# A change to a kernel

A Trainium2 kernel in Tile for eight cores. Each change is traced through the code before it is run; then its result is given, and at the end why.

## The inputs

From the reference program:

~~~python
kernel_name = 'mk_decoder_preln_d1_seqx_r8_2789e7'
~~~

The reference program's inputs, by name, type and shape, before any split over the cores:

~~~text
x: bfloat16 [32, 56, 128]
ctx_1024: bfloat16 [32, 1500, 128]
L0_attn_Wq: bfloat16 [128, 128]
L0_attn_Wk: bfloat16 [128, 128]
L0_attn_Wv: bfloat16 [128, 128]
L0_attn_Wo: bfloat16 [128, 128]
L0_xattn_wq: bfloat16 [128, 128]
L0_xattn_bq: bfloat16 [128]
L0_xattn_wk: bfloat16 [128, 128]
L0_xattn_bk: bfloat16 [128]
L0_xattn_wv: bfloat16 [128, 128]
L0_xattn_bv: bfloat16 [128]
L0_xattn_wo: bfloat16 [128, 128]
L0_xattn_bo: bfloat16 [128]
L0_ffn_w_router: bfloat16 [8, 128]
L0_ffn_w_gate: bfloat16 [256, 128]
L0_ffn_w_down: bfloat16 [8, 128, 256]
~~~

## The kernel

This version passes the check below. Parts that the changes do not touch are left out, as marked.

~~~python
import numpy as np
import ml_dtypes
import concourse.bass as bass
from concourse import mybir
F32 = mybir.dt.float32
BF16 = mybir.dt.bfloat16
F16 = mybir.dt.float16
ALU = mybir.AluOpType
AF = mybir.ActivationFunctionType
AX = mybir.AxisListType
ENG = mybir.EngineType
D = 128
H = 16
T = 56
S = 1500
NB = 4
KT = 12
# ... lines 18 to 20 left out
TAIL = 160
SHIFT = 7.0
W4 = 2 * H * T
CH = [(i * 256, min(256, S - i * 256)) for i in range(6)]
# ... lines 25 to 27 left out
def _xpos(length):
    base = (np.arange(0, 8, 2, dtype=np.float32) + np.float32(3.2)) / np.float32(11.2)
    min_pos = -length // 2
    max_pos = length + min_pos
    power = np.arange(min_pos, max_pos, dtype=np.float32) / np.float32(128)
    scale = base[None, :].astype(np.float64) ** power[:, None].astype(np.float64)
    inv_freq = 1.0 / 10000.0 ** (np.arange(4, dtype=np.float64) / 4)
    ang = np.arange(length, dtype=np.float64)[:, None] * inv_freq[None, :]
    return np.sin(ang), np.cos(ang), scale
def _tables():
    p = np.arange(128)
    pair = (p % 8) // 2
    sin, cos, scale = _xpos(S)
    kc = (cos / scale).T[pair] / GAMMA
    ks = (sin / scale).T[pair] / GAMMA
    ktab = np.stack([kc, ks], axis=1).astype(np.float32)
    sin, cos, scale = _xpos(T)
    f = GAMMA * 8.0 ** -0.5
    qc = (cos * scale).T[pair] * f
    qs = (sin * scale).T[pair] * f
    m4 = ((p[:, None] // 8) % 4 == np.arange(4)[None, :]).astype(np.float64)
    qtab = np.stack([m4[:, :, None] * qc[:, None, :], m4[:, :, None] * qs[:, None, :]], axis=1)
    qtab = qtab.astype(np.float32)
    eye = np.eye(128)
    rot = np.zeros((128, 128))
    for i in range(64):
# ... lines 54 to 61 stand in the diff
    m4s = m4 / np.sqrt(8.0)
    odd = (p // 8) % 2
    hsel = np.stack([odd == 0, odd == 1], axis=1).astype(np.float32)
    sh = np.full((128, 1), -SHIFT)
    ffc = np.concatenate([eye, m32, valid, m4s, hsel, sh], axis=1).astype(np.float32)
    rank = np.zeros((8, 8), np.float32)
    for r in range(8):
        rank[r, :r] = 1.0
    return ktab, qtab, bfc, ffc, rank
def kernel(tc, ins, outs):
    nc = tc.nc
    x, ctx, out = ins["x"], ins["ctx_1024"], outs[0]
    ktab_d, qtab_d, bfc_d, ffc_d, rank_d = [
        nc.inline_tensor(a, name="const_%d" % i) for i, a in enumerate(_tables())
    ]
    with (
        tc.sbuf_pool(name="const", bufs=1) as cp,
        tc.sbuf_pool(name="work", bufs=2) as wp,
        tc.psum_pool(name="psum", bufs=1) as pp,
    ):
        def small():
            return pp.tile([128, 512], F32, name="mm", tag="mm", bufs=1)
        def obank():
            return pp.tile([128, 512], F32, name="ob", tag="ob", bufs=1)
        nc.scalar.preload_act_table_set("natural_log_exp_and_others")
        xt = cp.tile([128, 2, D], BF16, name="xt")
        epsc = cp.tile([128, 1], F32, name="epsc")
        xf = x.rearrange("b t d -> (b t) d")
        nc.vector.memset(epsc[:], EPS)
# ... lines 91 to 104 stand in the diff
        wdn = cp.tile([128, 8, 256], BF16, name="wdn")
        rankw = cp.tile([128, 8], F32, name="rankw")
        def ctx_load(i):
            nc.sync.dma_start_transpose(out=ctxT[:, cuts[i]:cuts[i + 1]], in_=cflat[cuts[i]:cuts[i + 1], :])
        with tc.manual_schedule(engines={ENG.SP, ENG.Pool}):
# ... lines 110 to 133 stand in the diff
            pid = nc.sync.partition_id()
            nc.sync.dma_start(out=rankw[:], in_=rank_d[bass.ds(pid, 1), :].broadcast_to((128, 8)))
        e32 = ffc[:, 0:128]
        m32 = ffc[:, 128:130]
        valid = ffc[:, 130:131]
        m4s = ffc[:, 131:135]
        hsel = ffc[:, 135:137]
        shift = ffc[:, 137:138]
        ebf = bfc[:, 0:128]
        erot = bfc[:, 0:256]
# ... lines 144 to 163 stand in the diff
        AT = [cp.tile([128, 2, 128], F16, name="at%d" % i) for i in range(2)]
# ... lines 165 to 180 stand in the diff
            nc.vector.bn_stats(st[:], src)
# ... lines 182 to 188 stand in the diff
            A = wp.tile([112, n, 128], F16, name="A" + nm)
            nc.vector.tensor_tensor(
# ... lines 191 to 196 stand in the diff
        def fin_tr(ob, A, n, at):
            tp = ob[:, 272:272 + 112 * n]
            for i in range(n):
                nc.tensor.matmul(tp[:, 112 * i:112 * (i + 1)], lhsT=A[:, i, :], rhs=ebf[0:112, 0:112], start=True, stop=True)
            nc.vector.tensor_copy(at[:, 0:n, 0:112], tp.rearrange("p (n c) -> p n c", n=n))
        def fin_wo(ob, n, at, w, b0):
# ... lines 203 to 218 stand in the diff
        def vproj_chunk(b, q, alloc):
            ps = alloc()
            for j in range(4):
                k0 = b * S + key0(q * 4 + j)
                nc.tensor.matmul(ps[:, j * 128:(j + 1) * 128], lhsT=ctxT[:, k0:k0 + 128], rhs=xw[:, 4, :], start=True, stop=True)
            nc.scalar.copy(vaug[b][:, q * 4:q * 4 + 4, :, 0:16], ps[:].rearrange("p (j a c) -> p j a c", j=4, a=8))
# ... lines 225 to 230 stand in the diff
                M2[b % 2][:],
                tp[:, 0:112].unsqueeze(1).broadcast_to((128, 2, 112)),
                m32[:].unsqueeze(2).broadcast_to((128, 2, 112)),
                ALU.mult,
            )
        def standin_mm(b, g, ps):
            q = qbd[b][:].rearrange("p a t -> p (a t)")
            for j in range(2):
                nc.tensor.matmul(
                    ps[0:112, j * TAIL:(j + 1) * TAIL],
                    lhsT=q[32 * g:32 * g + 32, j * 112:(j + 1) * 112],
                    rhs=kT[32 * g:32 * g + 32, b, S - TAIL:S],
                    start=True, stop=True,
                )
        def standin_piece(b, g):
# ... lines 246 to 387 stand in the diff
        wgT = cp.tile([128, 2, 128], BF16, name="wgT")
        wdT = cp.tile([128, 2, 8, 128], BF16, name="wdT")
        def moe_weights(k):
            ps = small()
            if k == 0:
                nc.tensor.matmul(ps[:, 256:264], lhsT=wrn[:], rhs=ebf[0:8, 0:8], start=True, stop=True)
                for c in range(2):
                    nc.tensor.matmul(ps[:, c * 128:(c + 1) * 128], lhsT=wgn[:, c, :], rhs=ebf, start=True, stop=True)
                nc.vector.tensor_copy(wrT[:], ps[:, 256:264])
                nc.vector.tensor_copy(wgT[:].rearrange("p a b -> p (a b)"), ps[:, 0:256])
            else:
                c, eh = (k - 1) // 2, (k - 1) % 2
                for e in range(4):
                    nc.tensor.matmul(ps[:, e * 128:(e + 1) * 128], lhsT=wdn[:, eh * 4 + e, c * 128:(c + 1) * 128], rhs=ebf, start=True, stop=True)
                nc.vector.tensor_copy(wdT[:, c, eh * 4:eh * 4 + 4, :].rearrange("p a b -> p (a b)"), ps[:])
# ... lines 403 to 407 left out
        U = cp.tile([128, 2, 2, D], F32, name="U")
        lim = cp.tile([128, 2, 8], F32, name="lim")
        xn2 = cp.tile([128, 2, D], F32, name="xn2")
        x32 = cp.tile([128, 2, 128], F32, name="x32")
        x16 = cp.tile([128, 2, 128], F16, name="x16")
# ... lines 413 to 415 left out
        def moe_in(i):
            layernorm(xres[:, i, :], xn2[:, i, :], "c")
        def moe_t(i):
            ps = small()
            nc.tensor.transpose(ps[:, 0:128], xn2[:, i, :], e32)
            nc.vector.tensor_copy(x32[:, i, :], ps[:, 0:128])
            nc.vector.tensor_copy(x16[:, i, :], ps[:, 0:128])
        def moe_route(i, alloc):
            ps = alloc()
            nc.tensor.matmul(ps[:, 0:8], lhsT=x32[:, i, :], rhs=wrT[:], start=True, stop=True)
            nc.vector.tensor_copy(lg[:, i, :], ps[:, 0:8])
            nc.vector.max(m8[:, i, :], lg[:, i, :])
            nc.vector.tensor_scalar(mask[:, i, :], lg[:, i, :], m8[:, i, 1:2], valid, ALU.is_ge, ALU.mult)
        def moe_hid(i, alloc):
            ps = alloc()
            for c in range(2):
                nc.tensor.matmul(ps[:, c * 128:(c + 1) * 128], lhsT=wgT[:, c, :], rhs=x16[:, i, :], start=True, stop=True)
            th = wp.tile([128, 256], F32, name="th")
            nc.scalar.activation(th[:], ps[:, 0:256], AF.Exp, scale=-1.0)
            nc.scalar.activation(th[:], th[:], AF.Ln, bias=1.0)
            nc.scalar.activation(th[:], th[:], AF.Exp, scale=-1.0)
            nc.vector.tensor_tensor(hid[:, i, :], th[:], ps[:, 0:256], ALU.mult)
        def moe_gate(i):
            for j in range(2):
                nc.gpsimd.tensor_scalar(oh[:, i, j, :], lg[:, i, :], m8[:, i, j:j + 1], None, ALU.is_equal)
            nm = wp.tile([128, 1], F32, name="nm")
            nc.gpsimd.tensor_scalar(nm[:], m8[:, i, 0:1], -1.0, None, ALU.mult)
            ex = wp.tile([128, 8], F32, name="ex")
            nc.scalar.activation(ex[:], lg[:, i, :], AF.Exp, bias=nm[:], accum_out=sume[:, i:i + 1])
            nc.scalar.activation(g12[:, i, :], m8[:, i, 0:2], AF.Exp, bias=nm[:])
            nc.gpsimd.tensor_tensor(og[:, i, :, :], oh[:, i, :, :], g12[:, i, :].unsqueeze(2).broadcast_to((128, 2, 8)), ALU.mult)
# ... lines 447 to 449 left out
        def select(i, n, ps):
            for e in range(4 * n, 4 * n + 4):
                y = ps[:, (e % 4) * 128:(e % 4 + 1) * 128]
                for j in range(2):
                    if e == 0:
                        nc.vector.tensor_scalar_mul(U[:, i, j, :], y, oh[:, i, j, 0:1])
                    else:
                        nc.vector.scalar_tensor_tensor(U[:, i, j, :], y, oh[:, i, j, e:e + 1], U[:, i, j, :], ALU.mult, ALU.add)
        def moe_down(i, n):
            ps = small()
            down_mm(i, n, ps[:])
            select(i, n, ps[:])
        with tc.psum_pool(name="main", bufs=1, reuse_waits="tile") as mp:
            def big():
                return mp.tile([128, 2, 512], F32, name="sc", tag="sc", bufs=3)
            def scores(n):
                b, jp = n // 6, n % 6
                sl = [big(), big()]
                q = qbd[b][:].rearrange("p a t -> p (a t)")
# ... lines 469 to 481 stand in the diff
            obs = {}
            def pvmm(n):
                b, jp = n // 6, n % 6
                if jp == 0:
                    obs[b] = obank()
                op = obs[b]
# ... lines 488 to 495 stand in the diff
                fin_wo(obs[b], 1, AT[b % 2], 1, b)
                po = 64 * (b % 2)
                nc.vector.tensor_tensor(xres[po:po + 64, b // 2, :], xres[po:po + 64, b // 2, :], obs[b][po:po + 64, 0:128], ALU.add)
            def prep(b):
                P = []
                K = lambda c: P.append(lambda: kproj_chunk(b, c))
                K(5)
                K(0)
                for g in range(4):
                    P.append(lambda g=g: standin_piece(b, g))
                    if g == 1:
                        K(1)
                P.append(lambda: m2_build(b))
# ... lines 509 to 550 stand in the diff
            pc_ = obank()
            nc.tensor.matmul(pc_[:, 16:24], lhsT=ones, rhs=mask[:, 0, :], start=True, stop=False)
            nc.tensor.matmul(pc_[:, 16:24], lhsT=ones, rhs=mask[:, 1, :], start=False, stop=True)
            tot = cp.tile([128, 8], F32, name="tot")
# ... lines 555 to 557 left out
            with tc.collective(replica_groups=groups, shared_outs=[every[:]], sems=1) as cc:
                inc = cc.remote_dma_broadcast_einops(every[:], tot[:], remote_sem=cc.sems[0], repeat="R p f -> S p R f")
                cc.wait_inc(cc.sems[0], inc, acquire=[every[:]])
            moe_hid(1, lambda: big()[:, 0, :])
            moe_gate(1)
            pc2 = small()
# ... lines 564 to 566 left out
            nc.vector.tensor_scalar(lim[:].rearrange("p a b -> p (a b)"), pc2[:, 0:16], -1.0, CAP, ALU.mult, ALU.add)
# ... lines 568 to 573 left out
            nc.gpsimd.tensor_scalar(se[:], sume[:], 1e-6, None, ALU.mult)
            ew = wp.tile([128, 8, 8], F32, name="ew")
            nc.vector.tensor_tensor(ew[:], every[:], rankw[:].unsqueeze(2).broadcast_to((128, 8, 8)), ALU.mult)
            off = wp.tile([128, 8], F32, name="off")
            nc.vector.tensor_reduce(off[:], ew[:].rearrange("p r e -> p e r"), AX.X, ALU.add)
            keep = wp.tile([128, 2, 8], F32, name="keep")
            nc.vector.tensor_tensor(keep[:], lim[:], off[:].unsqueeze(1).broadcast_to((128, 2, 8)), ALU.is_ge)
            kk = wp.tile([128, 2, 2, 8], F32, name="kk")
            nc.vector.tensor_tensor(kk[:], og[:], keep[:].unsqueeze(2).broadcast_to((128, 2, 2, 8)), ALU.mult)
            kd = wp.tile([128, 2, 2], F32, name="kd")
            nc.vector.tensor_reduce(kd[:], kk[:], AX.X, ALU.add)
            sg = wp.tile([128, 2], F32, name="sg")
            nc.vector.tensor_tensor(sg[:], kd[:, :, 0], kd[:, :, 1], ALU.add)
            nc.vector.tensor_tensor(sg[:], sg[:], se[:], ALU.add)
            nc.vector.reciprocal(sg[:], sg[:])
            nc.vector.tensor_tensor(kd[:], kd[:], sg[:].unsqueeze(2).broadcast_to((128, 2, 2)), ALU.mult)
            ob = cp.tile([128, 2, D], BF16, name="ob_out")
# ... lines 591 to 596 left out
            with tc.collective(replica_groups=groups, shared_outs=[oall[:]], sems=1) as cc:
                inc = cc.remote_dma_broadcast_einops(oall[:], obf, remote_sem=cc.sems[0], repeat="R p f -> S p R f")
                cc.wait_inc(cc.sems[0], inc, acquire=[oall[:]])
            dst = out.rearrange("(r i b) t d -> b t (r i) d", r=8, i=2, b=2)
            for b2, eng in ((0, nc.sync), (1, nc.scalar)):
                eng.dma_start(out=dst[b2], in_=oall[64 * b2:64 * b2 + T, :, :].rearrange("p r (i d) -> p (r i) d", i=2))
~~~

## The check

Each version is built for the chip and then run in the instruction-level simulator with its race detector on. The run must end, and the outputs must be finite and agree with the reference within bounds. A version can fail by a data race, a semaphore race, a deadlock, NaN or inf, wrong values, a read of memory that it has not written, or a refusal by the build. The simulator fills memory that was never written with NaN and refuses most reads of bytes that still belong to an earlier tile. Tile gives a tile its slot at its first write; tiles of one tag take their slots in the order in which the code first writes them, while other ready work may be reordered; a deadlock over slots is found when the kernel is built.

## Change 1, to the kernel above

~~~diff
--- before.py
+++ after.py
@@ -54,8 +54,8 @@
         rot[2 * i, 2 * i + 1] = -1.0
         rot[2 * i + 1, 2 * i] = 1.0
     tri = (p[:, None] <= p[None, :]).astype(np.float64)
-    cneg = np.where(np.arange(128)[:, None] <= np.arange(T)[None, :], 0.0, -30000.0)
-    cneg = np.tile(cneg, (1, 8))
+    cneg = np.where((p % 64)[:, None] <= np.arange(T)[None, :], 0.0, -30000.0)
+    cneg = np.tile(cneg, (1, 4))
     bfc = np.concatenate([eye, rot.T, tri, np.ones((128, 128)), cneg], axis=1).astype(ml_dtypes.bfloat16)
     m32 = np.stack([p % 32 == 0, p % 32 == 1], axis=1).astype(np.float32)
     valid = ((p % 64) < 56).astype(np.float32)[:, None]
@@ -91,14 +91,15 @@
         nc.vector.memset(xt[96:128, 1, :], 0.0)
         wn = cp.tile([128, 8, D], BF16, name="wn")
         names = ["L0_attn_Wq", "L0_attn_Wk", "L0_attn_Wv", "L0_attn_Wo", "L0_xattn_wq", "L0_xattn_wk", "L0_xattn_wv", "L0_xattn_wo"]
-        bfc = cp.tile([128, 512 + 8 * T], BF16, name="bfc")
+        bfc = cp.tile([128, 512 + 4 * T], BF16, name="bfc")
         ffc = cp.tile([128, 138], F32, name="ffc")
         ctxT = cp.tile([128, NB * S], BF16, name="ctxT")
         cflat = ctx.rearrange("b s d -> (b s) d")
         cuts = [0, 1504, 3008, 4512, 6000]
         ktab = cp.tile([128, 2, S], F32, name="ktab")
         qtab = cp.tile([128, 2, 4, T], F32, name="qtab")
-        bcol = cp.tile([128, 3], BF16, name="bcol")
+        bcol = cp.tile([128, 4], BF16, name="bcol")
+        nc.vector.memset(bcol[:, 3:4], 0.0)
         brow = cp.tile([1, D], BF16, name="brow")
         wrn = cp.tile([8, D], BF16, name="wrn")
         wgn = cp.tile([128, 2, D], BF16, name="wgn")
@@ -110,24 +111,27 @@
             nc.sync.dma_start(out=xt[0:64, 0, :], in_=xf[0:64, :])
             nc.scalar.dma_start(out=xt[64:128, 0, :], in_=xf[56:120, :])
             nc.scalar.dma_start(out=bfc[:, 0:256], in_=bfc_d[:, 0:256])
-            for i in (0, 1, 2):
+            nc.sync.dma_start(out=bfc[:, 256:], in_=bfc_d[:, 256:])
+            for i in (0, 1, 2, 5):
                 nc.gpsimd.dma_start(out=wn[:, i, :], in_=ins[names[i]][:, :])
-            nc.sync.dma_start(out=bfc[:, 256:], in_=bfc_d[:, 256:])
+            nc.gpsimd.dma_start(out=bcol[:, 1:2], in_=ins["L0_xattn_bk"].rearrange("(p o) -> p o", o=1))
             nc.scalar.dma_start(out=ffc[:], in_=ffc_d[:, :])
+            nc.scalar.dma_start(out=xt[0:64, 1, :], in_=xf[112:176, :])
             ctx_load(0)
-            nc.scalar.dma_start(out=ktab[:, :, 1280:S], in_=ktab_d[:, :, 1280:S])
-            for i in (5, 6, 3, 7, 4):
+            nc.sync.dma_start(out=xt[64:120, 1, :], in_=xf[168:224, :])
+            nc.sync.dma_start(out=ktab[:, :, 1280:S], in_=ktab_d[:, :, 1280:S])
+            for i in (6, 3, 7, 4):
                 nc.gpsimd.dma_start(out=wn[:, i, :], in_=ins[names[i]][:, :])
-            for i, k in enumerate(["L0_xattn_bq", "L0_xattn_bk", "L0_xattn_bv"]):
-                nc.gpsimd.dma_start(out=bcol[:, i:i + 1], in_=ins[k].rearrange("(p o) -> p o", o=1))
+            nc.gpsimd.dma_start(out=bcol[:, 0:1], in_=ins["L0_xattn_bq"].rearrange("(p o) -> p o", o=1))
+            nc.gpsimd.dma_start(out=bcol[:, 2:3], in_=ins["L0_xattn_bv"].rearrange("(p o) -> p o", o=1))
             nc.gpsimd.dma_start(out=brow[:], in_=ins["L0_xattn_bo"].rearrange("(o p) -> o p", o=1))
-            nc.sync.dma_start(out=xt[0:64, 1, :], in_=xf[112:176, :])
-            nc.sync.dma_start(out=xt[64:120, 1, :], in_=xf[168:224, :])
-            nc.sync.dma_start(out=ktab[:, :, 0:512], in_=ktab_d[:, :, 0:512])
+            nc.sync.dma_start(out=ktab[:, :, 0:256], in_=ktab_d[:, :, 0:256])
             nc.sync.dma_start(out=qtab[:], in_=qtab_d[:, :, :, :])
-            nc.sync.dma_start(out=ktab[:, :, 512:1280], in_=ktab_d[:, :, 512:1280])
-            for i in range(1, 4):
-                ctx_load(i)
+            ctx_load(1)
+            nc.sync.dma_start(out=ktab[:, :, 256:768], in_=ktab_d[:, :, 256:768])
+            ctx_load(2)
+            ctx_load(3)
+            nc.sync.dma_start(out=ktab[:, :, 768:1280], in_=ktab_d[:, :, 768:1280])
             nc.sync.dma_start(out=wrn[:], in_=ins["L0_ffn_w_router"][:, :])
             nc.sync.dma_start(out=wgn[:], in_=ins["L0_ffn_w_gate"].rearrange("(c p) d -> p c d", p=128))
             nc.sync.dma_start(out=wdn[:], in_=ins["L0_ffn_w_down"].rearrange("e p h -> p e h"))
@@ -144,20 +148,22 @@
         rotT = bfc[:, 128:256]
         tri = bfc[:, 256:384]
         ones = bfc[:, 384:512]
-        cneg = bfc[:, 512:512 + 8 * T]
+        cneg = bfc[:, 512:736]
         wT = cp.tile([128, 3, D], BF16, name="wT")
-        wos = cp.tile([128, 2, 2, D], BF16, name="wos")
+        wos = [[cp.tile([128, D], BF16, name="wos%d%d" % (w, h)) for h in range(2)] for w in range(2)]
         xw = cp.tile([128, 5, D], BF16, name="xw")
         woT = cp.tile([128, D], BF16, name="woT")
-        bias = cp.tile([128, 8], F32, name="bias")
+        biasq = cp.tile([128, 2], F32, name="biasq")
+        biask = cp.tile([128, 2], F32, name="biask")
         bvb = cp.tile([128, D], BF16, name="bvb")
         cbias = cp.tile([128, D], F32, name="cbias")
         kT = cp.tile([128, NB, S], F16, name="kT")
         vaug = [cp.tile([128, KT, 8, 17], F16, name="vaug%d" % b) for b in range(NB)]
-        vself = cp.tile([128, NB, 8, 17], F16, name="vself")
-        NPT = 4
-        PT = [cp.tile([128, W4 + 16], BF16, name="pt%d" % i) for i in range(NPT)]
-        PS = [cp.tile([128, W4 + 16], F16, name="ps%d" % i) for i in range(2)]
+        vself = [cp.tile([128, 8, 17], F16, name="vself%d" % i) for i in range(2)]
+        NPT = 5
+        HW = W4 // 2
+        PT = [[cp.tile([128, HW + 16], BF16, name="pt%d_%d" % (i, h)) for h in range(2)] for i in range(NPT)]
+        PS = [[cp.tile([128, HW // 2 + 16], F16, name="ps%d_%d" % (i, h)) for h in range(2)] for i in range(2)]
         mx = [cp.tile([112, 4, 32], BF16, name="mx%d" % i) for i in range(2)]
         M2 = [cp.tile([128, 2, 112], BF16, name="m2_%d" % i) for i in range(2)]
         qbd = [cp.tile([128, 4, T], F16, name="qbd%d" % b) for b in range(NB)]
@@ -165,16 +171,21 @@
         xres = cp.tile([128, 2, D], F32, name="xres")
         rself = cp.tile([112, NB, 8], F32, name="rself")
         rx = cp.tile([112, NB, 8], F32, name="rx")
-        nc.vector.memset(vself[:, :, :, 16:17], 1.0)
-        for t in PS + PT:
-            nc.vector.memset(t[:, W4:], 0.0)
+        for t in vself:
+            nc.vector.memset(t[:, :, 16:17], 1.0)
+        for t in PS:
+            for h in range(2):
+                nc.vector.memset(t[h][:, HW // 2:], 0.0)
+        for t in PT:
+            for h in range(2):
+                nc.vector.memset(t[h][:, HW:], 0.0)
         for t in AT:
             nc.vector.memset(t[:], 0.0)
         for t in mx:
             nc.vector.memset(t[:], 0.0)
         for t in vaug:
             nc.vector.memset(t[:, :, :, 16:17], 1.0)
-        def layernorm(src, dst, nm):
+        def ln_stats(src, nm):
             st = wp.tile([128, 6], F32, name="st" + nm)
             mv = wp.tile([128, 2], F32, name="mv" + nm)
             rs = wp.tile([128, 1], F32, name="rs" + nm)
@@ -182,7 +193,11 @@
             nc.vector.bn_aggr(mv[:], st[:])
             nc.scalar.activation(rs[:], mv[:, 1:2], AF.Ln, bias=epsc[:])
             nc.scalar.activation(rs[:], rs[:], AF.Exp, scale=-0.5)
-            nc.vector.tensor_scalar(dst, src, mv[:, 0:1], rs[:], ALU.subtract, ALU.mult)
+            return mv, rs
+        def ln_apply(src, dst, mr):
+            nc.vector.tensor_scalar(dst, src, mr[0][:, 0:1], mr[1][:], ALU.subtract, ALU.mult)
+        def layernorm(src, dst, nm):
+            ln_apply(src, dst, ln_stats(src, nm))
         def fin_norm(ob, n, rec, nm):
             op = ob[:, 0:136 * n].rearrange("p (n a c) -> p n a c", n=n, a=8)
             nc.vector.reciprocal(rec, op[0:112, :, :, 16])
@@ -191,6 +206,18 @@
                 A[:].rearrange("p n (a c) -> p n a c", a=8),
                 op[0:112, :, :, 0:16],
                 rec.unsqueeze(3).broadcast_to((112, n, 8, 16)),
+                ALU.mult,
+            )
+            return A
+        def self_norm(op2, i):
+            op = op2[:, :, 0:136].rearrange("p n (a c) -> p n a c", a=8)
+            rec = rself[:, 2 * i:2 * i + 2, :]
+            nc.vector.reciprocal(rec, op[0:112, :, :, 16])
+            A = wp.tile([112, 2, 128], F16, name="As")
+            nc.vector.tensor_tensor(
+                A[:].rearrange("p n (a c) -> p n a c", a=8),
+                op[0:112, :, :, 0:16],
+                rec.unsqueeze(3).broadcast_to((112, 2, 8, 16)),
                 ALU.mult,
             )
             return A
@@ -203,16 +230,18 @@
             for i in range(n):
                 po = 64 * ((b0 + i) % 2)
                 for h2 in range(2):
-                    nc.tensor.matmul(ob[po:po + 64, 0:128], lhsT=at[:, i, 56 * h2:56 * h2 + 64], rhs=wos[:, w, h2, :], start=(h2 == 0), stop=(h2 == 1))
+                    nc.tensor.matmul(ob[po:po + 64, 0:128], lhsT=at[:, i, 56 * h2:56 * h2 + 64], rhs=wos[w][h2][:], start=(h2 == 0), stop=(h2 == 1))
+        made = set()
         def kproj_chunk(b, c):
+            made.add((b, c))
             c0, n = CH[c]
             ps = small()
             nc.tensor.matmul(ps[:, 0:n], lhsT=xw[:, 2, :], rhs=ctxT[:, b * S + c0:b * S + c0 + n], start=True, stop=True)
             nc.tensor.matmul(ps[:, 256:256 + n], lhsT=xw[:, 3, :], rhs=ctxT[:, b * S + c0:b * S + c0 + n], start=True, stop=True)
-            t1 = wp.tile([128, 256], F32, name="kt1")
-            t2 = wp.tile([128, 256], F32, name="kt2")
-            nc.vector.scalar_tensor_tensor(t1[:, 0:n], ps[:, 0:n], bias[:, 1:2], ktab[:, 0, c0:c0 + n], ALU.add, ALU.mult)
-            nc.vector.scalar_tensor_tensor(t2[:, 0:n], ps[:, 256:256 + n], bias[:, 5:6], ktab[:, 1, c0:c0 + n], ALU.add, ALU.mult)
+            t1 = wp.tile([128, 256], F32, name="kt1", bufs=4)
+            t2 = wp.tile([128, 256], F32, name="kt2", bufs=4)
+            nc.vector.scalar_tensor_tensor(t1[:, 0:n], ps[:, 0:n], biask[:, 0:1], ktab[:, 0, c0:c0 + n], ALU.add, ALU.mult)
+            nc.vector.scalar_tensor_tensor(t2[:, 0:n], ps[:, 256:256 + n], biask[:, 1:2], ktab[:, 1, c0:c0 + n], ALU.add, ALU.mult)
             nc.gpsimd.tensor_tensor(kT[:, b, c0:c0 + n], t1[:, 0:n], t2[:, 0:n], ALU.add)
         def key0(kt):
             return kt * 128 if kt < KT - 1 else S - 128
@@ -225,6 +254,7 @@
             if q == 2:
                 nc.gpsimd.memset(vaug[b][0:36, KT - 1, :, :], 0.0)
         def m2_build(b):
+            made.add((b, "m"))
             tp = small()
             nc.tensor.matmul(tp[:, 0:112], lhsT=mx[b % 2][:].rearrange("p a b -> p (a b)"), rhs=ebf[0:112, 0:112], start=True, stop=True)
             nc.vector.tensor_tensor(
@@ -246,142 +276,152 @@
             ps = small()
             standin_mm(b, g, ps[:])
             nc.vector.tensor_reduce(mx[b % 2][:, g, 0:2], ps[0:112, 0:2 * TAIL].rearrange("p (j s) -> p j s", j=2), AX.X, ALU.max, negate=True)
-        with tc.psum_pool(name="pro", bufs=1) as pro:
+        xn = cp.tile([128, 2, D], F16, name="xn")
+        xnT = [cp.tile([128, 128], F16, name="xnT%d" % i) for i in range(2)]
+        skT = [cp.tile([128, 128], F16, name="skT%d" % i) for i in range(2)]
+        sq = [cp.tile([128, 2, 4, T], F16, name="sq%d" % i) for i in range(2)]
+        xnq = cp.tile([128, 2, D], F16, name="xnq")
+        xqT = [cp.tile([128, 128], F16, name="xqT%d" % i) for i in range(2)]
+        def self_t(i, ps):
+            nc.tensor.matmul(ps[:, 0:128], lhsT=xn[:, i, :], rhs=ebf, start=True, stop=True)
+            nc.vector.tensor_copy(xnT[i][:], ps[:, 0:128])
+        def self_qkv(i, ps):
+            nc.tensor.matmul(ps[:, 0:128], lhsT=wT[:, 0, :], rhs=xnT[i][:], start=True, stop=True)
+            nc.tensor.matmul(ps[:, 128:256], lhsT=wT[:, 1, :], rhs=xnT[i][:], start=True, stop=True)
+            nc.tensor.matmul(ps[:, 256:384], lhsT=xnT[i][:], rhs=wT[:, 2, :], start=True, stop=True)
+            nc.vector.tensor_tensor(
+                sq[i][:],
+                ps[:, 0:128].rearrange("p (b t) -> p b t", b=2)[:, :, 0:T].unsqueeze(2).broadcast_to((128, 2, 4, T)),
+                m4s.unsqueeze(1).unsqueeze(3).broadcast_to((128, 2, 4, T)),
+                ALU.mult,
+            )
+            nc.scalar.copy(skT[i][:], ps[:, 128:256])
+            nc.scalar.copy(vself[i][:, :, 0:16], ps[:, 256:384].rearrange("p (a c) -> p a c", a=8))
+        def self_mask(pss):
+            for g in range(4):
+                nc.tensor.matmul(pss[g // 2][:, g % 2, 0:224], lhsT=ebf, rhs=cneg, start=True, stop=False, skip_group_check=True)
+        def self_scores(i, pss):
+            for bb in range(2):
+                for g in range(4):
+                    nc.tensor.matmul(
+                        pss[g // 2][64 * bb:64 * bb + 64, g % 2, 0:224],
+                        lhsT=skT[i][32 * g:32 * g + 32, 64 * bb:64 * bb + 64],
+                        rhs=sq[i][32 * g:32 * g + 32, bb, :, :].rearrange("p a b -> p (a b)"),
+                        start=False, stop=True, skip_group_check=True,
+                    )
+            for hf in range(2):
+                nc.scalar.activation(
+                    PS[i][hf][:, 0:448].rearrange("p (g c) -> p g c", g=2),
+                    pss[hf][:, :, 0:224],
+                    AF.Exp, bias=shift,
+                )
+        def self_pv(i, bb, op):
+            r = slice(64 * bb, 64 * bb + 64)
+            for hp in range(8):
+                c0 = (hp % 4) * 112
+                nc.tensor.matmul(op[:, hp * 17:hp * 17 + 17], lhsT=PS[i][hp // 4][r, c0:c0 + 128], rhs=vself[i][r, hp, :], start=True, stop=True)
+        def self_res(i, ob):
+            nc.vector.tensor_tensor(xres[:, i, :], xt[:, i, :], ob[:, 0:128], ALU.add)
+        def cross_t(i, ps):
+            nc.tensor.matmul(ps[:, 0:128], lhsT=xnq[:, i, :], rhs=ebf, start=True, stop=True)
+            nc.vector.tensor_copy(xqT[i][:], ps[:, 0:128])
+        def cross_mm(i, ps):
+            nc.tensor.matmul(ps[:, 0:128], lhsT=xw[:, 0, :], rhs=xqT[i][:], start=True, stop=True)
+            nc.tensor.matmul(ps[:, 128:256], lhsT=xw[:, 1, :], rhs=xqT[i][:], start=True, stop=True)
+        def cross_rot(b, ps, eng):
+            bb = b % 2
+            t1 = wp.tile([128, 4, T], F32, name="qt1")
+            t2 = wp.tile([128, 4, T], F32, name="qt2")
+            for j, t in enumerate((t1, t2)):
+                src = ps[:, j * 128 + bb * 64:j * 128 + bb * 64 + T].unsqueeze(1).broadcast_to((128, 4, T))
+                nc.vector.scalar_tensor_tensor(t[:], src, biasq[:, j:j + 1], qtab[:, j, :, :], ALU.add, ALU.mult)
+            eng.tensor_tensor(qbd[b][:], t1[:], t2[:], ALU.add)
+        ALLE = {ENG.PE, ENG.Activation, ENG.DVE, ENG.Pool}
+        with tc.psum_pool(name="pro", bufs=1) as pro, tc.manual_schedule(engines=ALLE):
             def c2():
                 return pro.tile([128, 2, 512], F32, name="c2", tag="c2", bufs=2)
             def fl():
                 return pro.tile([128, 512], F32, name="fl", tag="fl", bufs=2)
-            xn = cp.tile([128, 2, D], F16, name="xn")
-            xnT = cp.tile([128, 256], F16, name="xnT")
-            skT = cp.tile([128, 256], F16, name="skT")
-            sq = cp.tile([128, NB, 4, T], F16, name="sq")
-            xnq = cp.tile([128, 2, D], F16, name="xnq")
-            xqT = cp.tile([128, 256], F16, name="xqT")
-            def self_w():
-                ps = fl()
-                for i in range(3):
-                    nc.tensor.matmul(ps[:, i * 128:(i + 1) * 128], lhsT=wn[:, i, :], rhs=ebf, start=True, stop=True)
-                nc.vector.tensor_copy(wT[:].rearrange("p a b -> p (a b)"), ps[:, 0:384])
-            def self_qkv(i):
-                ps = fl()
-                for j, l in ((0, 128 * i), ):
-                    nc.tensor.matmul(ps[:, 0:128], lhsT=xn[:, i, :], rhs=ebf, start=True, stop=True)
-                nc.vector.tensor_copy(xnT[:, i * 128:(i + 1) * 128], ps[:, 0:128])
-                ps = fl()
-                xs = xnT[:, i * 128:(i + 1) * 128]
-                nc.tensor.matmul(ps[:, 0:128], lhsT=wT[:, 0, :], rhs=xs, start=True, stop=True)
-                nc.tensor.matmul(ps[:, 128:256], lhsT=wT[:, 1, :], rhs=xs, start=True, stop=True)
-                for bb in range(2):
-                    nc.tensor.matmul(ps[0:T, 256 + bb * 128:384 + bb * 128], lhsT=xs[:, bb * 64:bb * 64 + T], rhs=wT[:, 2, :], start=True, stop=True)
-                nc.vector.tensor_tensor(
-                    sq[:, 2 * i:2 * i + 2, :, :],
-                    ps[:, 0:128].rearrange("p (b t) -> p b t", b=2)[:, :, 0:T].unsqueeze(2).broadcast_to((128, 2, 4, T)),
-                    m4s.unsqueeze(1).unsqueeze(3).broadcast_to((128, 2, 4, T)),
-                    ALU.mult,
-                )
-                nc.scalar.copy(skT[:, i * 128:(i + 1) * 128], ps[:, 128:256])
-                nc.scalar.copy(vself[0:T, 2 * i:2 * i + 2, :, 0:16], ps[0:T, 256:512].rearrange("p (b a c) -> p b a c", b=2, a=8))
-            def self_mask():
-                pss = [c2(), c2()]
-                for g in range(4):
-                    nc.tensor.matmul(pss[g // 2][0:T, g % 2, 0:448], lhsT=ebf[0:T, 0:T], rhs=cneg[0:T, :], start=True, stop=False, skip_group_check=True)
-                return pss
-            def self_scores(i, pss):
-                for bb in range(2):
-                    b = 2 * i + bb
-                    for g in range(4):
-                        nc.tensor.matmul(
-                            pss[g // 2][0:T, g % 2, bb * 224:(bb + 1) * 224],
-                            lhsT=skT[32 * g:32 * g + 32, b * 64:b * 64 + T],
-                            rhs=sq[32 * g:32 * g + 32, b, :, :].rearrange("p a b -> p (a b)"),
-                            start=False, stop=True, skip_group_check=True,
-                        )
-                for hf in range(2):
-                    nc.scalar.activation(
-                        PS[i][0:T, 0:W4].rearrange("p (j g c) -> p g j c", j=2, g=4)[:, 2 * hf:2 * hf + 2],
-                        pss[hf][0:T, :, 0:448].rearrange("p g (j c) -> p g j c", j=2),
-                        AF.Exp, bias=shift[0:T, :],
-                    )
-            def self_out(i):
-                ob = obank()
-                for bb in range(2):
-                    for hp in range(8):
-                        c0 = bb * 896 + hp * 112
-                        nc.tensor.matmul(ob[:, bb * 136 + hp * 17:bb * 136 + hp * 17 + 17], lhsT=PS[i][0:T, c0:c0 + 128], rhs=vself[0:T, 2 * i + bb, hp, :], start=True, stop=True)
-                A = fin_norm(ob, 2, rself[:, 2 * i:2 * i + 2, :], "s")
-                fin_tr(ob, A, 2, AT[i])
-                fin_wo(ob, 2, AT[i], 0, 0)
-                nc.vector.tensor_tensor(xres[:, i, :], xt[:, i, :], ob[:, 0:128], ALU.add)
-            def cross_q(i):
-                layernorm(xres[:, i, :], xnq[:, i, :], "b")
-                nc.gpsimd.tensor_tensor(xres[:, i, :], xres[:, i, :], cbias[:], ALU.add)
-                ps = fl()
-                nc.tensor.matmul(ps[:, 0:128], lhsT=xnq[:, i, :], rhs=ebf, start=True, stop=True)
-                nc.vector.tensor_copy(xqT[:, i * 128:(i + 1) * 128], ps[:, 0:128])
-                ps = fl()
-                nc.tensor.matmul(ps[:, 0:128], lhsT=xw[:, 0, :], rhs=xqT[:, i * 128:(i + 1) * 128], start=True, stop=True)
-                nc.tensor.matmul(ps[:, 128:256], lhsT=xw[:, 1, :], rhs=xqT[:, i * 128:(i + 1) * 128], start=True, stop=True)
-                for bb in range(2):
-                    b = 2 * i + bb
-                    t1 = wp.tile([128, 4, T], F32, name="qt1")
-                    t2 = wp.tile([128, 4, T], F32, name="qt2")
-                    for j, t in enumerate((t1, t2)):
-                        src = ps[:, j * 128 + bb * 64:j * 128 + bb * 64 + T].unsqueeze(1).broadcast_to((128, 4, T))
-                        nc.vector.scalar_tensor_tensor(t[:], src, bias[:, 4 * j:4 * j + 1], qtab[:, j, :, :], ALU.add, ALU.mult)
-                    (nc.vector if b == 0 else nc.gpsimd).tensor_tensor(qbd[b][:], t1[:], t2[:], ALU.add)
-            layernorm(xt[:, 0, :], xn[:, 0, :], "a")
-            self_w()
-            m0 = self_mask()
-            self_qkv(0)
-            self_scores(0, m0)
-            ps = fl()
-            for i in range(2):
-                nc.tensor.matmul(ps[:, i * 256:(i + 1) * 256], lhsT=wn[:, 4 + i, :], rhs=erot, start=True, stop=True)
-            nc.scalar.copy(xw[:, 0:4, :].rearrange("p a b -> p (a b)"), ps[:])
-            ps = fl()
-            nc.tensor.matmul(ps[:, 0:128], lhsT=wn[:, 6, :], rhs=ebf, start=True, stop=True)
-            nc.tensor.matmul(ps[:, 128:256], lhsT=wn[:, 3, :], rhs=ebf, start=True, stop=True)
-            nc.tensor.matmul(ps[:, 256:384], lhsT=wn[:, 7, :], rhs=ebf, start=True, stop=True)
-            nc.scalar.copy(xw[:, 4, :], ps[:, 0:128])
+            mr0 = ln_stats(xt[:, 0, :], "a")
+            ln_apply(xt[:, 0, :], xn[:, 0, :], mr0)
+            psw = fl()
+            for i in range(3):
+                nc.tensor.matmul(psw[:, i * 128:(i + 1) * 128], lhsT=wn[:, i, :], rhs=ebf, start=True, stop=True)
+            nc.scalar.copy(wT[:].rearrange("p a b -> p (a b)"), psw[:, 0:384])
+            sc0 = [c2(), c2()]
+            self_mask(sc0)
+            self_t(0, fl())
+            self_qkv(0, fl())
+            psk = fl()
+            nc.tensor.matmul(psk[:, 0:256], lhsT=wn[:, 5, :], rhs=erot, start=True, stop=True)
+            nc.scalar.copy(xw[:, 2:4, :].rearrange("p a b -> p (a b)"), psk[:, 0:256])
+            self_scores(0, sc0)
+            mr1 = ln_stats(xt[:, 1, :], "a")
+            ln_apply(xt[:, 1, :], xn[:, 1, :], mr1)
+            psb = fl()
+            nc.tensor.matmul(psb[:, 0:1], lhsT=ebf, rhs=bcol[:, 1:2], start=True, stop=True)
+            nc.tensor.matmul(psb[:, 1:2], lhsT=rotT, rhs=bcol[:, 1:2], start=True, stop=True)
+            nc.vector.tensor_copy(biask[:], psb[:, 0:2])
+            kproj_chunk(0, 5)
+            psv = fl()
+            for k, i in enumerate((6, 3, 7)):
+                nc.tensor.matmul(psv[:, k * 128:(k + 1) * 128], lhsT=wn[:, i, :], rhs=ebf, start=True, stop=True)
+            nc.scalar.copy(xw[:, 4, :], psv[:, 0:128])
             for w in range(2):
                 for h2 in range(2):
-                    nc.scalar.activation(wos[:, w, h2, :], ps[:, 128 + w * 128:256 + w * 128], AF.Copy, scale=hsel[:, h2:h2 + 1])
-            nc.vector.tensor_copy(woT[:], ps[:, 256:384])
+                    nc.scalar.activation(wos[w][h2][:], psv[:, 128 + w * 128:256 + w * 128], AF.Copy, scale=hsel[:, h2:h2 + 1])
+                if w == 0:
+                    op0 = c2()
+                    self_pv(0, 0, op0[:, 0, :])
+                    self_pv(0, 1, op0[:, 1, :])
+            A0 = self_norm(op0, 0)
+            nc.scalar.copy(woT[:], psv[:, 256:384])
+            self_t(1, fl())
+            ob = obank()
+            fin_tr(ob, A0, 2, AT[0])
+            vproj_chunk(0, 0, fl)
+            fin_wo(ob, 2, AT[0], 0, 0)
+            self_res(0, ob)
+            mrb0 = ln_stats(xres[:, 0, :], "b")
+            self_qkv(1, fl())
+            psq = fl()
+            nc.tensor.matmul(psq[:, 0:256], lhsT=wn[:, 4, :], rhs=erot, start=True, stop=True)
+            nc.scalar.copy(xw[:, 0:2, :].rearrange("p a b -> p (a b)"), psq[:, 0:256])
+            ln_apply(xres[:, 0, :], xnq[:, 0, :], mrb0)
             ps = fl()
-            nc.tensor.matmul(ps[:, 0:3], lhsT=ebf, rhs=bcol[:], start=True, stop=True)
-            nc.tensor.matmul(ps[:, 4:7], lhsT=rotT, rhs=bcol[:], start=True, stop=True)
-            nc.vector.tensor_copy(bias[:, 0:3], ps[:, 0:3])
-            nc.vector.tensor_copy(bias[:, 4:7], ps[:, 4:7])
+            nc.tensor.matmul(ps[:, 0:1], lhsT=ebf, rhs=bcol[:, 0:1], start=True, stop=True)
+            nc.tensor.matmul(ps[:, 1:2], lhsT=rotT, rhs=bcol[:, 0:1], start=True, stop=True)
+            nc.scalar.copy(biasq[:], ps[:, 0:2])
+            vproj_chunk(0, 1, fl)
+            cross_t(0, fl())
+            sc1 = [c2(), c2()]
+            self_mask(sc1)
+            psx = fl()
+            cross_mm(0, psx)
+            kproj_chunk(0, 0)
+            cross_rot(0, psx, nc.vector)
+            self_scores(1, sc1)
+            vproj_chunk(0, 2, fl)
+            pss = [c2(), c2()]
+            for g in range(4):
+                standin_mm(0, g, pss[g // 2][:, g % 2, :])
+            cross_rot(1, psx, nc.gpsimd)
+            for hf in range(2):
+                nc.vector.tensor_reduce(
+                    mx[0][:, 2 * hf:2 * hf + 2, 0:2],
+                    pss[hf][0:112, :, 0:2 * TAIL].rearrange("p g (j s) -> p g j s", j=2),
+                    AX.X, ALU.max, negate=True,
+                )
             nc.gpsimd.tensor_copy(bvb[:], bcol[:, 2:3].broadcast_to((128, 128)))
+            for q in range(3):
+                vproj_chunk(1, q, fl)
             ps = fl()
             nc.tensor.matmul(ps[:, 0:128], lhsT=bvb[:], rhs=woT[:], start=True, stop=False)
             nc.tensor.matmul(ps[:, 0:128], lhsT=ones[0:1, :], rhs=brow[:], start=False, stop=True)
             nc.scalar.copy(cbias[:], ps[:, 0:128])
-            self_out(0)
-            cross_q(0)
-            kproj_chunk(0, 5)
-            kproj_chunk(0, 0)
-            for hf in range(2):
-                ps = c2()
-                for gg in range(2):
-                    standin_mm(0, 2 * hf + gg, ps[:, gg, :])
-                nc.vector.tensor_reduce(
-                    mx[0][:, 2 * hf:2 * hf + 2, 0:2],
-                    ps[0:112, :, 0:2 * TAIL].rearrange("p g (j s) -> p g j s", j=2),
-                    AX.X, ALU.max, negate=True,
-                )
+            nc.gpsimd.tensor_tensor(xres[:, 0, :], xres[:, 0, :], cbias[:], ALU.add)
             m2_build(0)
-            for c in range(1, 5):
-                kproj_chunk(0, c)
-            for q in range(3):
-                vproj_chunk(0, q, fl)
-            layernorm(xt[:, 1, :], xn[:, 1, :], "a")
-            m1 = self_mask()
-            self_qkv(1)
-            self_scores(1, m1)
-            self_out(1)
-            cross_q(1)
-            for b in range(1, NB):
+            for b in range(2, NB):
                 for q in range(3):
                     vproj_chunk(b, q, fl)
         wrT = cp.tile([128, 8], F32, name="wrT")
@@ -469,13 +509,14 @@
                 m2 = M2[b % 2][:].rearrange("p a t -> p (a t)")
                 for jj in range(2):
                     k0 = key0(2 * jp + jj)
+                    assert {(b, k0 // 256), (b, (k0 + 127) // 256), (b, "m")} <= made, (n, queue)
                     for g in range(4):
                         nc.tensor.matmul(sl[g // 2][:, g % 2, jj * 224:(jj + 1) * 224], lhsT=ones[32 * g:32 * g + 32, :], rhs=m2[32 * g:32 * g + 32, :], start=True, stop=False)
                     for g in range(4):
                         nc.tensor.matmul(sl[g // 2][:, g % 2, jj * 224:(jj + 1) * 224], lhsT=kT[32 * g:32 * g + 32, b, k0:k0 + 128], rhs=q[32 * g:32 * g + 32, :], start=False, stop=True)
                 for hf in range(2):
                     nc.scalar.activation(
-                        PT[n % NPT][:, 0:W4].rearrange("p (j g c) -> p g j c", j=2, g=4)[:, 2 * hf:2 * hf + 2],
+                        PT[n % NPT][hf][:, 0:HW].rearrange("p (j g c) -> p g j c", j=2, g=2),
                         sl[hf][:, :, 0:448].rearrange("p g (j c) -> p g j c", j=2),
                         AF.Exp,
                     )
@@ -488,8 +529,8 @@
                 for jj in range(2):
                     kt = 2 * jp + jj
                     for hp in range(8):
-                        c0 = jj * 896 + hp * 112
-                        nc.tensor.matmul(op[:, hp * 17:hp * 17 + 17], lhsT=PT[n % NPT][:, c0:c0 + 128], rhs=vaug[b][:, kt, hp, :], start=(kt == 0 and hp == 0), stop=(kt == KT - 1), skip_group_check=True)
+                        c0 = jj * 448 + (hp % 4) * 112
+                        nc.tensor.matmul(op[:, hp * 17:hp * 17 + 17], lhsT=PT[n % NPT][hp // 4][:, c0:c0 + 128], rhs=vaug[b][:, kt, hp, :], start=(kt == 0 and hp == 0), stop=(kt == KT - 1), skip_group_check=True)
             def fin_b(b, A):
                 fin_tr(obs[b], A, 1, AT[b % 2])
             def fin_c(b):
@@ -509,42 +550,78 @@
                 for c in range(2, 5):
                     K(c)
                 return P
-            queue = []
-            with tc.manual_schedule(engines={ENG.PE, ENG.Activation}):
+            def late0():
+                ob1[0] = obank()
+                self_pv(1, 0, ob1[0][:])
+            def late1():
+                self_pv(1, 1, ob1[0][:, 136:])
+                ob1.append(fin_norm(ob1[0], 2, rself[:, 2:4, :], "s"))
+            def late2():
+                fin_tr(ob1[0], ob1[1], 2, AT[1])
+            def late3():
+                fin_wo(ob1[0], 2, AT[1], 0, 0)
+                self_res(1, ob1[0])
+            def late4():
+                layernorm(xres[:, 1, :], xnq[:, 1, :], "b")
+                nc.gpsimd.tensor_tensor(xres[:, 1, :], xres[:, 1, :], cbias[:], ALU.add)
+            def late5():
+                cross_t(1, small())
+            def late6():
+                ps = small()
+                cross_mm(1, ps)
+                cross_rot(2, ps, nc.gpsimd)
+                cross_rot(3, ps, nc.gpsimd)
+            ob1 = [None]
+            K = lambda b, c: [lambda: kproj_chunk(b, c)]
+            SI = lambda b, g: [lambda: standin_piece(b, g)]
+            F = lambda f, *a: [lambda: f(*a)]
+            def prep(b):
+                return K(b, 5) + K(b, 0) + SI(b, 0) + SI(b, 1) + K(b, 1) + SI(b, 2) + SI(b, 3) + F(m2_build, b) + K(b, 2) + K(b, 3) + K(b, 4)
+            queue = K(0, 2) + K(0, 3) + K(0, 4) + prep(1)[:8] + F(late5) + F(late6) + prep(1)[8:] + prep(2) + prep(3)
+            queue += [lambda k=k: moe_weights(k) for k in range(5)]
+            queue += F(moe_in, 0) + F(moe_t, 0) + F(moe_route, 0, small) + F(moe_hid, 0, small) + F(moe_gate, 0) + F(moe_down, 0, 0) + F(moe_down, 0, 1)
+            def pop():
+                if queue:
+                    queue.pop(0)()
+            with tc.manual_schedule(engines=ALLE):
                 scores(0)
+                kproj_chunk(0, 1)
+                A = None
                 for n in range(24):
                     b, jp = n // 6, n % 6
-                    if jp == 0:
-                        if b + 1 < NB:
-                            queue += prep(b + 1)
-                        if b == 2:
-                            queue += [lambda k=k: moe_weights(k) for k in range(5)]
-                            queue.append(lambda: moe_in(0))
-                        if b == 3:
-                            queue += [lambda: moe_t(0), lambda: moe_route(0, small), lambda: moe_hid(0, small), lambda: moe_gate(0), lambda: moe_down(0, 0), lambda: moe_down(0, 1)]
                     if n + 1 < 24:
                         scores(n + 1)
-                    if jp == 0 and b > 0:
+                    if n == 0:
+                        late0()
+                        pop()
+                        late1()
+                    elif n == 1:
+                        late2()
+                        pop()
+                        late3()
+                        late4()
+                        pop()
+                    elif jp == 0:
                         fin_b(b - 1, A)
-                        if queue:
-                            queue.pop(0)()
+                        pop()
                         fin_c(b - 1)
+                        pop()
                     else:
-                        if queue:
-                            queue.pop(0)()
-                        if jp == 1 and b > 0:
+                        pop()
+                        if n == 2:
+                            pvmm(0)
+                        if jp == 1 or n == 2:
                             pvmm(n - 1)
                         pvmm(n)
-                        if queue:
-                            queue.pop(0)()
-                    if jp == 0 and b == 0:
-                        pass
+                        pop()
+                        if jp in (2, 4):
+                            pop()
                     if jp == 5:
                         A = fin_norm(obs[b], 1, rx[:, b:b + 1, :], "x")
+                while queue:
+                    pop()
                 fin_b(3, A)
                 fin_c(3)
-                while queue:
-                    queue.pop(0)()
             moe_in(1)
             moe_t(1)
             moe_route(1, small)
~~~

### Trace

1. Inventory, in diff order.
 - `cneg`: now `(p % 64)` rows, tiled 4 times (224 columns); `bfc` 736 wide; `bcol` [128, 4] with a memset of column 3.
 - DMA list reordered over SP, Activation and Pool; `ktab` cut at 256, 768, 1280.
 - `wos`, `vself`, `PT`, `PS` split into separate tiles; `bias` becomes `biasq`, `biask`; `NPT = 5`; tail memsets rewritten.
 - `layernorm` split into `ln_stats` and `ln_apply`; `self_norm` added.
 - `kproj_chunk` records `made`; `kt1`, `kt2` get bufs=4.
 - Prologue rewritten under a manual schedule of four engines (tags c2, fl, ob, mm).
 - `scores` asserts on `made`; `pvmm` indexes split PT; `late0..6`, a new `prep` and a new queue.

2. Mask and tables. `np.tile(cneg, (1, 4))` gives [128, 224]; 512 + 224 = 736 matches `bfc` and `bfc[:, 512:736]`. Key row p with p % 64 of 56 or more exceeds every t up to 55, so it gets -30000. Those pad keys hold finite data: `xt[0:64, 0]`, `xt[64:128, 0]` and `xt[0:64, 1]` load 64 real rows; `xt[64:120, 1]` loads 56, and the memset of 96:128 leaves 120:128 at zero. exp(-30000 + s - 7) is 0.

3. DMA coverage. `wn` rows 0,1,2,5 then 6,3,7,4: all eight. `bcol` columns 1, 0, 2 loaded. `ktab` 1280:S, 0:256, 256:768, 768:1280: complete. Every `ctx_load` is still on SP, so only one stream transposes; the Trainium skill's DMA page warns of two such streams. All sources of the new reads are written.

4. Self attention, i = 0. `skT[0]` is [128,128]; scores take `[32g:32g+32, 64bb:64bb+64]`, M = 64, to partitions 64bb, columns 0:224 of bank g % 2 of tile g // 2. Each bank sees only one row tile g after the mask. The full-width mask starts the group, scores add with start=False. Do the row-tiled scores meet the mask in the bank? Full-array matmuls `self_t`, `self_qkv` stand between for i = 0, and `cross_mm`, `kproj_chunk` for i = 1. The exp reads 128 x 2 x 224, all written. PS columns 0:448 written, 448:464 memset; `c0 + 128` peaks at 336 + 128 = 464. In bounds.

5. Head order: g = 2hf + gg lands at gg*224 in half hf, so pair hp sits in half hp // 4 at (hp % 4)*112. The same test for PT: j*448 + g*224, maximum 448 + 336 + 128 = 912 = HW + 16. `vself[i]` holds keys of both batches on partitions; `r` selects the same 64 in both operands. Agreement holds.

6. Biases. Old columns 1 and 5 were k and rotated k; `biask` 0 and 1 come from `ebf` and `rotT` times `bcol[:, 1:2]`. `biasq[:, j:j+1]` replaces 4*j. Written before `kproj_chunk(0, 5)` and `cross_rot(0)`.

7. Prologue banks: mm 1 + ob 1 + c2 2x2 + fl 2 = 8. Main: 2 + 3x2 = 8. Could a slot wait on a later instruction? c2: sc0 fills two; `op0` follows the exp of sc0; sc1 follows that exp and `self_norm`; `pss` follows the exp of sc1. fl: `psv` is live until the `woT` copy, before `self_t(1)` needs another; `psx` is live from `cross_mm(0)` to `cross_rot(1)`, with only `vproj_chunk(0, 2)` allocating fl between, which takes the second slot. Every release precedes the next claim in the common program order, so no cycle forms.

8. Queue and assertion. Pops: n=0 one, n=1 two, n=2 three, n=3 two, n=4 three. `scores(2)` at n=1 needs chunk 2: first popped. `scores(4)` at n=3 needs chunk 4: popped at n=1. `scores(6)` at n=5 needs (1, 0) and (1, "m"): 11 pops so far, and `m2_build(1)` is index 10. Exactly enough. n=5 pops `late5`, `late6`, so `qbd[2]` precedes the prep(2) stand-ins. `m2_build(2)` is index 23, popped at n=10, before `scores(12)` at n=11 and after `scores(5)` last used M2[0]. `m2_build(3)`, index 34, pops at n=15, before `scores(18)` at n=17.

9. `moe_in(0)` is index 43, popped at n=18 or 19, after `fin_c(1)` at n=12 completes `xres[:, 0, :]`. Its cbias is added in the prologue after `ln_apply` read it. `late3` and `late4` write `xres[:, 1, :]` at n=1, before `fin_c(2)` at n=18.

10. PT ring. At n=2 `scores(3)` is issued before `pvmm(0)`, `pvmm(1)`, `pvmm(2)`: four live of five. Nothing is dropped: n=1 skips, n=2 catches up; n=7 does 6 and 7. `ob` has one slot: `ob1` ends with `self_res` in `late3` (n=1), `obs[0]` starts at n=2; `obs[1]` starts at n=7 after `fin_c(0)` at n=6.

11. `late0` writes `ob1[0][:]` from row tile 0:64, and `late1` writes `ob1[0][:, 136:]` from row tile 64:128, in the same bank. Can they be in the array together? The Trainium skill's PSUM page says different row tiles must not access one bank at once, and software must order them. Between them stands `pop()`, which is `kproj_chunk(0, 2)`: two K = 128, N = 256 matmuls occupying all rows, on the same in-order engine. The TensorE page says matmuls start and complete in program order, so the last 17-column matmul of `late0` is done before the full-array pair is. The prologue's counterpart uses two banks of `op0`. `fin_tr` then waits for the DVE through A.

12. Legality. `cross_rot` on Pool adds SBUF tiles only; Pool's `xres`, `cbias`, `bvb` are in SBUF. `self_norm` reads one PSUM tensor input, with `rec` in SBUF. `fin_norm(..., 2, ..., "s")` matches the As shape [112, 2, 128]. `wos[w][h2]` is filled for all four before any `fin_wo`. AT is zeroed whole, so columns 112:120 read zero. The second `prep` replaces the first; its outer `K(b, c)` is bound before use. New SBUF bytes are a few KiB and partly offset by smaller tiles.

13. No fault follows from the printed lines. The riskiest access is `late1` writing the bank that `late0` wrote from the other row tile; the full-array `kproj_chunk(0, 2)` popped between closes it. The tightest count is the 11 pops before `scores(6)`, which holds exactly. The forecast is a pass, with residual doubt about the bank rule.

Verdict before the run: it passes the check (chance of passing: 77 in 100).

### Result

The version failed with a data race.

~~~text
concourse.bass_interp.WorkerRaceCondition: Worker process crashed during simulation: 1 (exit code 1), 2 (exit code 1), 3 (exit code 1), 4 (exit code 1), 5 (exit code 1), 6 (exit code 1), 7 (exit code 1), 8 (exit code 1)
Worker 1 raised bass_rust.PsumBankConflict: PSUM bank conflict (core 0): PE WRITE(ob_576) and the earlier PE WRITE(ob_576) both use PSUM bank 1, partitions 0-31, and nothing orders them: the earlier instruction is PE instruction #348 and engine PE is only synchronized with PE instructions through #300. PSUM collision: two Tensor Engine matmuls from different row tiles (stationary operands at SBUF partitions 0 and 64, tiling mode 64x128) write the same PSUM bank quadrant (partitions 0-127 and 0-127) without ordering. The PE array runs different row tiles of one tiling mode concurrently; on trn2 [cut]
Prior Instruction I-584 :  PE Matmult out=[dt.float32@ob_576_set+119:[[512, 128], [1, 17]]] in=[dt.float16@vself1_175_set+119:[[136, 64], [1, 17]], dt.float16@ps1_1_189_set+336:[[464, 64], [1, 128]]] start_tensor_calc=True stop_tensor_calc=True tile_size=(64, 128) tile_position=(0, 0) ldweights=False  layer=timed_kernel
Current Instruction I-593 :  PE Matmult out=[dt.float32@ob_576_set+136:[[512, 128], [1, 17]]] in=[dt.float16@vself1_175_set+8704:[[136, 64], [1, 17]], dt.float16@ps1_0_188_set+29696:[[464, 64], [1, 128]]] start_tensor_calc=True stop_tensor_calc=True tile_size=(64, 128) tile_position=(64, 0) ldweights=False  layer=timed_kernel
Prior Instruction Traceback:
File "kernel.py", line 595, in kernel
late0()
File "kernel.py", line 555, in late0
self_pv(1, 0, ob1[0][:])
File "kernel.py", line 322, in self_pv
nc.tensor.matmul(op[:, hp * 17:hp * 17 + 17], lhsT=PS[i][hp // 4][r, c0:c0 + 128], rhs=vself[i][r, hp, :], start=True, stop=True)
E
~~~

## Trying a fix

The message, cut near its end, sets two PE writes to `ob_576` in bank 1 against each other. The earlier, I-584, is PE #348: `late0`'s last matmul (hp 7, offset 119), from row tile 0 of mode 64x128. I-593 is the first matmul of `late1` (offset 136), from row tile 64. Change 1 keeps the two batches in one `obank()`, but through `self_pv(1, 1, ob1[0][:, 136:])` it reads the second batch from row tile 64. The popped `kproj_chunk(0, 2)` supplies queue order only, and PE is synchronized only through #300, so step 11's argument fails. A repair can be a wait or an explicit drain between them, or separate banks, as `op0` has. All eight banks are taken, but `mm` holds only `kproj_chunk`'s finished work there, so the second batch fits in `small()` without forcing a DVE step between the halves.

~~~diff
--- before.py
+++ after.py
@@ -555,6 +555,18 @@
                 self_pv(1, 0, ob1[0][:])
             def late1():
-                self_pv(1, 1, ob1[0][:, 136:])
-                ob1.append(fin_norm(ob1[0], 2, rself[:, 2:4, :], "s"))
+                ps = small()
+                self_pv(1, 1, ps[:])
+                A = wp.tile([112, 2, 128], F16, name="As")
+                for j, t in enumerate((ob1[0], ps)):
+                    op = t[:, 0:136].rearrange("p (a c) -> p a c", a=8)
+                    rec = rself[:, 2 + j, :]
+                    nc.vector.reciprocal(rec, op[0:112, :, 16])
+                    nc.vector.tensor_tensor(
+                        A[:, j, :].rearrange("p (a c) -> p a c", a=8),
+                        op[0:112, :, 0:16],
+                        rec.unsqueeze(2).broadcast_to((112, 8, 16)),
+                        ALU.mult,
+                    )
+                ob1.append(A)
             def late2():
                 fin_tr(ob1[0], ob1[1], 2, AT[1])
~~~

Row tile 64 now writes the `mm` bank, and `ob` sees only row tile 0 before `fin_tr`, which waits for the DVE through `A`. The `mm` slot waits for the reads of `kproj_chunk(0, 2)` and is free again after the normalisation, before the next pop, so no slot cycle arises. PSUM stays at eight banks. The remaining risks are a fault later in the main loop that this one hid and the new 3-D slices; both look small. Chance of passing: 85 in 100.

The patched version passed the check.

The run confirms that the conflict between `late0` and `late1` is gone and that no second fault shows; it was not a run on a chip. The patch cures the fault with separate banks. The cause's "without forcing a DVE step between the halves" is false: `small()` has one slot, so the second half waits for the DVE reads of `kproj_chunk(0, 2)`. The patch also replaces the one `fin_norm` over both batches by a normalisation of each batch.

## Why change 1 failed

The PSUM page's rule decides: different row tiles of one tiling mode must not write the same PSUM bank quadrant at the same time, disjoint columns included, and the message finds that nothing orders these two writes. Before the change, `self_out` read `PS[i][0:T, ...]` for both batches, one row position for every matmul.

On a chip, the PSUM page measures error 1004 or wrong sums when such writes overlap. Whether the full-array matmuls of `kproj_chunk(0, 2)` between them prevent overlap on silicon is not run, so harm there is unclear.

The trace in hindsight. Step 11 found the exact place and then closed it with "the last 17-column matmul of `late0` is done before the full-array pair is". That took program order on PE for the synchronisation the PSUM page asks of software. The TensorE page does say matmuls start and complete in program order, but it also shows matmuls of different row tiles in flight together, so that order by itself does not say that the earlier write has ended when the later one starts; the PSUM page's warning was the one to heed. Step 13 repeats the error where it says that no fault follows from the printed lines and that the popped `kproj_chunk(0, 2)` "closes it".

The printed code held the hint: the prologue gives the matching pair for i = 0 two banks, `self_pv(0, 0, op0[:, 0, :])` and `self_pv(0, 1, op0[:, 1, :])`. The patched version does the same with `ob` and `mm`.

Step 4 leans on the same separator argument for the mask and the scores; the message does not name that pair, and the patched version keeps those lines.

To carry over. When a change moves matmul operands to another start partition, so that different row tiles of one tiling mode write the same PSUM bank quadrant, give each row tile its own PSUM bank, or see that a wait or an explicit drain puts the end of one row tile's writes before the start of the other's, as the DVE read of the one `mm` slot does between the stand-in pieces; unrelated full-array matmuls issued on PE between the two writes did not count as ordering here.
